# A change to a kernel

A Trainium2 kernel in raw Bass. Each change is traced through the code before it is run; then its result is given, and at the end why.

## The inputs

The reference program's inputs, by name, type and shape:

~~~text
x: float32 [12500, 64]
src: int32 [200000]
dst: int32 [200000]
edge_attr_16: float32 [200000, 16]
edge_attr_32: float32 [200000, 32]
edge_weight: float32 [200000]
L1_gnn_u: float32 [16, 1]
L1_gnn_W1: float32 [97, 128]
L1_gnn_b1: float32 [128]
L1_gnn_W2: float32 [128, 64]
L1_gnn_b2: float32 [64]
L2_gnn_W1: float32 [64, 64]
L2_gnn_b1: float32 [64]
L2_gnn_W2: float32 [64, 64]
L2_gnn_b2: float32 [64]
L3_gnn_W_node: float32 [64, 64]
L3_gnn_W_edge: float32 [16, 4]
L3_gnn_attn_src: float32 [4, 16]
L3_gnn_attn_dst: float32 [4, 16]
L3_gnn_ln_gamma: float32 [64]
L3_gnn_ln_beta: float32 [64]
~~~

## The kernel

This version passes the check below. Parts that the changes do not touch are left out, as marked.

~~~python
import concourse.bass as bass
from concourse import mybir
from contextlib import ExitStack
P = 128
N_NODES, N_EDGES, D = 12500, 200000, 64
KN = -(-N_NODES // P)
NP = KN * P
J = 16
Q = 4
NB = -(-N_EDGES // (P * 2 * J))
L = NB * 2 * J
R = 4
NBLK = 2 * NB
CHUNKS = tuple((c, min(c + P, L)) for c in range(0, L, P))
TURNS, REST = NBLK // R, NBLK % R
EP = P * L
E32, E16, HEADS, HID = 32, 16, 4, 128
HD = D // HEADS
LOW = 128
HIGH = NP // LOW
TW = D + E32 + 1
W01 = D + 2 * E32
W3 = D + HEADS
W3S = D + 2 * HEADS
HS = HD + 1
GT = 4
PARTS = ((0, 28), (28, 56), (56, 84), (84, KN))
# ... lines 28 to 33 left out
ADDED = {
    "state": 2 * NB, "stored0": 16 * NB, "stored1": 16 * NB,
# ... lines 36 to 39 left out
    "lifted": NBLK,
    "onehots": 2 * NB, "onehots_used": 2 * NB, "flag": 1, "flagrow": 1, "chain": (J - 1) * NBLK,
}
PASSES, CONVS = ("src", "c1", "c2", "at"), ("c1", "c2", "at")
ORDER = dict.fromkeys(ADDED, PASSES)
ORDER.update(dict.fromkeys((*(f"gathered{r}" for r in range(R)), "table", "table_out", "chain"),
                           CONVS))
ORDER["lifted"] = ("c1", "c2")
ORDER.update(dict.fromkeys(("onehots", "onehots_used"), ("dst", "src")))
ORDER.update(dict.fromkeys(("flag", "flagrow"), ("dst", "src")))
def upto(stage, name):
    return ORDER[name].index(stage) * ADDED[name]
# ... lines 52 to 65 left out
NORM_STEPS = ("centre", "square", "var", "scale")
# ... lines 67 to 78 left out
class Steps:
# ... lines 80 to 83 left out
    def done(self, ins):
        ins.then_inc(self.sem, 1)
# ... lines 86 to 93 left out
def program(nc, a, out):
    with ExitStack() as ctx:
        def sb(name, shape, dt=f32):
            return ctx.enter_context(nc.sbuf_tensor(name, shape, dt))
        def ps(name, shape):
            return ctx.enter_context(nc.psum_tensor(name, shape, f32))
# ... lines 100 to 104 left out
        adst_at_start = dram("adst_at_start", (EP, HEADS))
# ... lines 106 to 110 left out
        table = {"c1": dram("table_c1", (NP, D)), "c2": dram("table_c2", (NP, D)),
                 "at": dram("table_at", (NP, W3))}
        adst_table = dram("adst_table", (NP, HEADS))
        bound = {(o, w): dram(f"{w}_{o}", (HIGH, LOW)) for o in ("src", "dst") for w in ("start", "end")}
        x = sb("x", [P, KN * D])
        hrows = sb("hrows", [P, KN * W3])
# ... lines 117 to 120 left out
        digits = {(o, w): sb(f"{w}_{o}", [P, L + J], bf16) for o in ("src", "dst") for w in ("hi", "lo")}
        same_dst = sb("same_dst", [P, L])
# ... lines 123 to 132 left out
        conv_rows = hrows[:, KN * HEADS:KN * HEADS + KN * D]
        before = sb("before", [P, P])
        after = sb("after", [P, P])
# ... lines 136 to 140 left out
        nstart = {o: sb(f"nstart_{o}", [P, KN]) for o in ("src", "dst")}
        nend = {o: sb(f"nend_{o}", [P, KN]) for o in ("src", "dst")}
        has = {o: sb(f"has_{o}", [P, KN]) for o in ("src", "dst")}
        end_i = {o: sb(f"end_i_{o}", [P, KN], i32) for o in ("src", "dst")}
# ... lines 145 to 148 left out
        flagrow = {o: sb(f"flagrow_{o}", [P, P]) for o in ("src", "dst")}
# ... lines 150 to 159 left out
        first_end = {o: sb(f"first_end_{o}", [P, 1]) for o in ("src", "dst")}
        fix_from = {o: sb(f"fix_from_{o}", [P, 1], i32) for o in ("src", "dst")}
        fix_to = {o: sb(f"fix_to_{o}", [P, 1], i32) for o in ("src", "dst")}
        fix_tmp = sb("fix_tmp", [P, 2])
        fix_rows = sb("fix_rows", [P, W01])
        fix_exp = sb("fix_exp", [P, 2 * HEADS])
# ... lines 166 to 176 left out
        wedge = sb("wedge", [P, J // 2 * HEADS])
# ... lines 178 to 182 left out
        first_adst = sb("first_adst", [P, HEADS])
# ... lines 184 to 188 left out
        def carve(tensor, parts, dt=f32):
            at, got = 0, {}
            for name, size in parts:
                got[name] = tensor[:, at:at + size]
                at += size
            assert at <= tensor.shape[1], at
            return got
        cut = carve(arena_b, [("onehot", 2 * J * (LOW + HIGH) // 2), *((f"rows{r}", J * TW) for r in range(R)),
# ... lines 197 to 204 left out
        hi_in = [cut[f"hi{h}"].bitcast(bf16)[0:HIGH, :] for h in range(2)]
        early = carve(arena_a, [("zeros", J * D), ("ih", Q * HIGH // 2), ("il", Q * LOW // 2),
                                ("xs0", J * D), ("xs1", J * D), ("xb0", J * D), ("xb1", J * D),
                                ("ids0", J * P), ("ids1", J * P), ("hi_t1", J * P)])
        ranking = carve(hrows, [("snap0", J * LOW), ("snap1", J * LOW), ("hi_t0", J * P)])
# ... lines 210 to 215 left out
        hi_turned = early["hi_t1"].bitcast(bf16)[:, 0:len(CHUNKS) * P]
        zeros = early["zeros"]
        xs = [early[f"xs{h}"].rearrange("p (j f) -> p j f", f=D) for h in range(2)]
        xb = [early[f"xb{h}"].rearrange("p (j f) -> p j f", f=D) for h in range(2)]
        iota_hi = early["ih"].bitcast(bf16).rearrange("p (n t) -> p n t", t=Q)
        iota_lo = early["il"].bitcast(bf16).rearrange("p (n t) -> p n t", t=Q)
        def in_groups(table):
            return table.rearrange("p (g n) t -> p g n t", g=1).to_broadcast([P, J // Q, table.shape[1], Q])
        def spread(digit, n):
            return digit.rearrange("p (g o t) -> p g o t", o=1, t=Q).to_broadcast([P, J // Q, n, Q])
        def one(onehot, k):
            return onehot[:, k // Q, :, k % Q]
        late = carve(hrows, [(f"tb{h}", J * TW) for h in range(R)])
# ... lines 229 to 253 stand in the diff
                S[name] = sem(name)
            return S[name]
        mrep = chunk_max_t[:, 0:W3S]
        work = carve(arena_b, [("t0", GT * P), ("t1", GT * P), ("r0", GT * P), ("r1", GT * P),
                               ("y", PK * D), ("y1", PK * D), ("s", PK * D), ("adst", KN * HEADS), ("e", PK * HEADS)])
        block = ctx.enter_context(nc.Block())
        def by_head(rows3):
            return rows3[:, :, 0:W3].rearrange("p k (c d) -> p k c d", d=HS)
        def slots(name):
            return late[name].rearrange("p (c j) -> p c j", j=J + 1)
        def rows_of(dram_ap, w):
            return dram_ap[0:EP, :].rearrange("(p l) w -> p (l w)", p=P)
# ... lines 266 to 270 left out
        def _(sp):
            src_v = a["src"].rearrange("(p l) -> p l", p=P)
            dst_v = a["dst"].rearrange("(p l) -> p l", p=P)
# ... lines 274 to 285 left out
            sp.dma_start(rows_of(adst_at_start, HEADS).rearrange("p (n z) -> p n z", n=7),
                         bf(zeros[:, 0:L * HEADS // 7], 7)).then_inc(s("zeroed"), 16)
            for g, rows_g in states.items():
# ... lines 289 to 303 left out
            for two in range(2):
                half = slice(two * D, (two + 1) * D)
                sp.dma_start(wc["c1"][half, half], a["L2_W1"]).then_inc(wl, 16)
                sp.dma_start(wc["c2"][half, half], a["L2_W2"]).then_inc(wl, 16)
                sp.dma_start(wc["at"][half, half], a["W_node"]).then_inc(wl, 16)
                sp.dma_start(bc1[half, :], col(a["L2_b1"])).then_inc(wl, 16)
            sp.dma_start(bc2[:, :], rep(a["L2_b2"])).then_inc(wl, 16)
            sp.wait_ge(s("wedge_zero"), 1)
            for j in range(J // 2):
                sp.dma_start(wedge[j * E16:(j + 1) * E16, j * HEADS:(j + 1) * HEADS], a["W_edge"])\
# ... lines 314 to 320 left out
            for to, held in ((ids_rows, ids_turned), (hi_rows, hi_turned)):
                sp.dma_start(to[0:whole, :].rearrange("(c t) p -> t c p", t=P),
                             held[:, 0:whole].rearrange("t (c p) -> t c p", p=P)).then_inc(s("ids_out"), 16)
                sp.dma_start(to[whole:L, :], held[0:rest, whole:whole + P]).then_inc(s("ids_out"), 16)
            for n, o in enumerate(("dst", "src")):
# ... lines 326 to 343 left out
            for n in range(NBLK):
# ... lines 345 to 355 left out
            load_a32(NBLK - 1)
            for n in range(NBLK, NBLK + R):
# ... lines 358 to 366 left out
            def body(i, blocks=R, more=True):
                for h in range(blocks):
                    if more:
                        if later(i) or h >= 2:
                            sp.wait_ge(s("state"), i * R + h - 1)
# ... lines 372 to 374 left out
            def write_src(b, h):
                sp.wait_ge(s("state"), b + 1)
# ... lines 377 to 388 left out
            def write(i, h, g, w):
                sp.wait_ge(s("state"), upto(g, "state") + i * 2 + h + 1)
# ... lines 391 to 397 left out
            for g, w in (("c1", D), ("c2", D), ("at", W3S)):
                tw = W3 if g == "at" else D
                for p in range(len(PARTS)):
                    c0, c1 = columns(p)
                    sp.wait_ge(s("table"), upto(g, "table") + p + 1)
# ... lines 403 to 406 left out
                if g == "at":
                    sp.dma_start(adst_table.rearrange("(p k) w -> p (k w)", p=P), work["adst"])\
                      .then_inc(s("adst_table_out"), 16)
                    sp.wait_ge(s("adst_scattered"), 16 * KN)
                    sp.dma_start(arena_b[:, 0:L * HEADS], rows_of(adst_at_start, HEADS))\
# ... lines 412 to 415 left out
                if g == "at":
                    for n in range(3):
                        load_a16(n)
                    for n in range(NBLK):
                        write(n // 2, n % 2, g, w)
                        if n + 3 < NBLK:
# ... lines 422 to 432 left out
        def _(pool):
# ... lines 434 to 454 left out
            first_ends("dst", dst_i[:, 1:2])
            for n in range(NBLK):
# ... lines 457 to 464 left out
            def node_states(g, w, o):
                for h in range(2):
                    pool.wait_ge(s(f"stored{h}"), upto(g, f"stored{h}") + 16 * NB)
                pool.indirect_dma_start(out=fix_rows[:, 0:w], out_offset=None, in_=states[g],
                                        in_offset=AT(ap=fix_from[o][:, 0:1], axis=0)).then_inc(s("fix_in"), 16)
                pool.wait_ge(s("chunk_end"), upto(g, "chunk_end") + 1)
                pool.wait_ge(s("fixed"), upto(g, "fixed") + 1)
# ... lines 472 to 474 left out
                pool.wait_ge(s("fix_out"), upto(g, "fix_out") + 16)
# ... lines 476 to 486 left out
            for g, w in (("c1", D), ("c2", D), ("at", W3)):
                if g == "at":
                    for p in range(len(PARTS)):
                        pool.wait_ge(s("table"), upto("at", "table") + p + 1)
                        for k in range(*columns(p)):
                            pool.indirect_dma_start(out=adst_at_start, out_offset=AT(ap=start_i[:, k:k + 1], axis=0),
                                                    in_=work["adst"][:, k * HEADS:(k + 1) * HEADS], in_offset=None,
                                                    bounds_check=EP - 1, oob_is_err=False)\
                                .then_inc(s("adst_scattered"), 16)
                    pool.wait_ge(s("adst_table_out"), 16)
                    pool.indirect_dma_start(out=first_adst[:, :], out_offset=None, in_=adst_table,
                                            in_offset=AT(ap=dst_i[:, 1:2], axis=0))\
                        .then_inc(s("first_adst_in"), 16)
                pool.wait_ge(s("table_out"), upto(g, "table_out") + 16 * len(PARTS))
# ... lines 501 to 507 stand in the diff
                    for k in range(J):
                        pool.indirect_dma_start(out=gb[r][:, k * w:(k + 1) * w], out_offset=None, in_=table[g],
                                                in_offset=AT(ap=src_i[:, n * J + k:n * J + k + 1], axis=0))\
                            .then_inc(s(f"gathered{r}"), 16)
                node_states(g, W3S if g == "at" else D, "dst")
        roots = [0]
        def rstd(act, p):
            c0, c1 = columns(p)
            roots[0] += 1
            act.wait_ge(s("var"), roots[0])
            act.activation(stat2[:, c0:c1], stat2[:, c0:c1], ACT.Sqrt).then_inc(s("root"), 1)
        def turned_act(act, g, p, i):
            n, rows_in, q = turned_size(g, p, i), (3 * E32 if g == "mlp" else P), (FIRST[g, p] + i) % 2
            act.wait_ge(s("turned"), FIRST[g, p] + i + 1)
            to, got = work[f"t{q}"][0:rows_in, 0:n * P], bank[1 + q][0:rows_in, 0:n * P]
            if g == "c2":
                ins = act.activation(to, got, ACT.Relu, bias=bc1[:, 0:1])
            else:
                ins = act.activation(to, got, ACT.Copy)
            ins.then_inc(s("group_t"), 1)
        def hidden_act(act, p, i):
            n, at = groups(p)[i][1], FIRST_MLP["mlp", p] + i
            act.wait_ge(s("mlp_hid"), at + 1)
            act.activation(work[f"r{at % 2}"][:, 0:n * P], bank[3 + at % 2][:, 0:n * P], ACT.Relu, bias=b1[:, 0:1])\
# ... lines 532 to 535 left out
        def lift(act, g):
            for n in range(NBLK):
                h, r = n % 2, n % R
                act.wait_ge(s(f"gathered{r}"), upto(g, f"gathered{r}") + (n // R + 1) * (16 * J))
                if n >= 2:
                    act.wait_ge(s("state"), upto(g, "state") + n - 1)
                for m in range(2):
                    ins = act.activation(lifted_rows[h][m][:, :], gb[r][:, m * 512:(m + 1) * 512], ACT.Copy)
                ins.then_inc(s("lifted"), 1)
        def attention_act(act):
            def mask_of(n):
                act.activation(msk[n % 2][:, 0:HEADS * (J + 1)].rearrange("p (c j) -> p c j", j=J + 1)[:, :, 1:J + 1],
                               bf(same_dst[:, n * J:(n + 1) * J], HEADS), ACT.Copy).then_inc(s("at_mask"), 1)
            def edges_turned(n):
                act.wait_ge(s("edges_turned"), n + 1)
                if n >= 2:
                    act.wait_ge(s("edges_scored"), n - 1)
                act.activation(a16t[n % 2], p_turned[n % 2], ACT.Copy).then_inc(s("edges_t"), 1)
            act.wait_ge(s("at_begun"), 1)
            mask_of(0)
            edges_turned(0)
            for n in range(NBLK):
                if n + 1 < NBLK:
                    if n:
                        act.wait_ge(s("at_args"), n)
                    mask_of(n + 1)
# ... lines 562 to 570 stand in the diff
            act.wait_ge(s("at_fix_args"), 1)
            act.activation(fix_exp[:, :], fix_exp[:, :], ACT.Exp).then_inc(s("at_fix_exp"), 1)
        @block.scalar
        def _(act):
            for c, (t0, t1) in enumerate(CHUNKS):
                w = t1 - t0
                act.wait_ge(s("ids_spread"), 2 * c + 1)
                act.activation(ids_turned[0:w, c * P:(c + 1) * P], bank[1 + c % 3][0:w, 0:P], ACT.Copy)\
                    .then_inc(s("ids_copied"), 1)
                act.wait_ge(s("ids_spread"), 2 * c + 2)
                act.activation(hi_turned[0:w, c * P:(c + 1) * P], bank[4 + c % 3][0:w, 0:P], ACT.Copy)\
                    .then_inc(s("ids_copied"), 1)
            act.wait_ge(s("w_loaded"), 16)
            act.activation(decay[:, :], decay[:, :], ACT.Exp, scale=-1.0).then_inc(s("decay_ready"), 1)
            def snapped(n):
                act.wait_ge(s("hist_added"), n + 1)
                for q in range(J // Q):
                    ins = act.activation(snap[n % 2][:, q * Q * LOW:(q + 1) * Q * LOW], hist4[q], ACT.Copy)
                ins.then_inc(s("snap_ready"), 1)
            def hi_t_of(n):
# ... lines 591 to 594 left out
                act.activation(hi_t[n % 2], digit, ACT.Relu, bias=ones[0:HIGH, 0:1], scale=-1.0)\
# ... lines 596 to 598 left out
            for n in range(NBLK):
                if n + 1 < NBLK:
# ... lines 601 to 604 left out
                for k in range(J):
# ... lines 606 to 608 left out
                    ins = act.activation(rows[n % R][:, k, 0:D], xb[n % 2][:, k, :], ACT.Copy, scale=decay[:, t:t + 1])
                ins.then_inc(s("scaled"), 1)
# ... lines 611 to 638 left out
        def _(pe):
            for n, o in enumerate(("dst", "src")):
                if n == 0:
                    pe.wait_ge(s("consts"), 1)
                    pe.wait_ge(s("ids_ready"), 1)
                    for c, (t0, t1) in enumerate(CHUNKS):
                        if c >= 3:
                            pe.wait_ge(s("ids_copied"), 2 * (c - 3) + 2)
                        pe.matmul(bank[1 + c % 3][0:t1 - t0, 0:P], src_f[:, t0:t1], ident[:, :], start=True, stop=True,
                                  is_transpose=True).then_inc(s("ids_spread"), 1)
                        pe.matmul(bank[4 + c % 3][0:t1 - t0, 0:P], digits["src", "hi"][:, t0:t1], ident_b[:, :],
# ... lines 650 to 653 left out
                streams = 1 if o == "dst" else J
                if o == "dst":
# ... lines 656 to 659 left out
                def body(i):
                    for h in range(2):
                        pe.wait_ge(s("onehots"), upto(o, "onehots") + i * 2 + h + 1)
                        for k in range(J):
                            last = pe.matmul(hist[k % streams], one(oh_hi[h], k), one(oh_lo[h], k), start=False, stop=False)
                        last.then_inc(s("onehots_used"), 1)
                turns(pe, body)
                if o == "dst":
                    last = pe.matmul(hist[0], zero_b[:, 0:HIGH], zero_b[:, 0:LOW], start=False, stop=True)
                else:
                    for q in range(J // Q):
                        last = pe.matmul(hist4[q], zero_b[:, 0:HIGH], bf(zero_b[:, 0:LOW], Q), start=False, stop=True)
                last.then_inc(s("hist_ready"), 1)
# ... lines 673 to 675 left out
                if o == "dst":
# ... lines 677 to 680 left out
            for q in range(J // Q):
                last = pe.matmul(hist4[q], ident[0:HIGH, 0:HIGH], bases[:, q * Q * LOW:(q + 1) * Q * LOW], start=True,
                                 stop=True)
            last.then_inc(s("hist_added"), 1)
            for n in range(NBLK):
# ... lines 686 to 688 left out
                for k in range(J):
                    last = pe.matmul(hist[k], one(oh_hi[h], k), one(oh_lo[h], k), start=False, stop=True,
                                     skip_group_check=True)
                last.then_inc(s("hist_added"), 1)
                pe.wait_ge(s("hi_t_ready"), n + 1)
                for q in range(J // Q):
                    if n:
                        pe.wait_ge(s("selected"), (n - 1) * (J // Q) + q + 1)
                    for k in range(q * Q, (q + 1) * Q):
                        at = slice(k * P, (k + 1) * P)
                        last = pe.matmul(p_cnt[q][:, k % Q * P:(k % Q + 1) * P], hi_t[h][:, at], snap[h][:, at],
                                         start=True, stop=True)
                    last.then_inc(s("counted"), 1)
            def flagrow_src():
                pe.wait_ge(s("flag"), upto("src", "flag") + 1)
                pe.matmul(p_small[:, 128:256], ones[:, :], diag[:, :], start=True, stop=True)\
                  .then_inc(s("flagrow"), 1)
            def carries(g, w):
                pe.wait_ge(s("chunk_end"), upto(g, "chunk_end") + 1)
# ... lines 708 to 714 left out
                pe.wait_ge(s("carry_t"), upto(g, "carry_t") + 1)
# ... lines 716 to 724 left out
            def turn_group(g, p, i):
# ... lines 726 to 729 left out
                for t in range(n):
                    rows_in = source(g, c0 + t * (1 if g == "mlp" else 2))
                    last = pe.matmul(bank[1 + q][0:rows_in.shape[1], t * P:(t + 1) * P], rows_in, ident[:, :],
                                     start=True, stop=True, is_transpose=True)
                last.then_inc(s("turned"), 1)
            def dense(g, p):
# ... lines 736 to 738 left out
                for i in range(len(groups(p))):
# ... lines 740 to 742 left out
                    if g == "mlp":
                        m = FIRST_MLP[g, p] + i
                        pe.matmul(bank[3 + m % 2][:, 0:n * P], w1[:, :], turned, start=True, stop=True)\
# ... lines 746 to 753 left out
                    for t in range(n):
                        w_out = w.shape[1]
                        last = pe.matmul(bank[5 + at % 2][:, t * w_out:(t + 1) * w_out], turned[:, t * P:(t + 1) * P], w[:, :],
                                         start=True, stop=True)
                    last.then_inc(s("prod"), 1)
# ... lines 759 to 769 left out
            half = J // 2 * E16
            def turn_edges(n):
# ... lines 772 to 775 left out
                for m in range(2):
                    last = pe.matmul(p_turned[h][:, m * P:(m + 1) * P], a16[h][:, m * half:(m + 1) * half], ident[:, :],
                                     start=True, stop=True, is_transpose=True)
                last.then_inc(s("edges_turned"), 1)
            pe.wait_ge(s("at_begun"), 1)
            pe.wait_ge(s("wedge_in"), 16 * (J // 2))
            for n in range(NBLK):
# ... lines 783 to 786 left out
                for m in range(2):
                    last = pe.matmul(p_score[n % 2][:, m * J // 2 * HEADS:(m + 1) * J // 2 * HEADS],
                                     a16t[n % 2][:, m * P:(m + 1) * P], wedge[:, :], start=True, stop=True)
                last.then_inc(s("edges_scored"), 1)
            carries("at", W3S)
        @block.vector
        def _(v):
            chain = [0]
            def link(ins):
                chain[0] += 1
                ins.then_inc(s("v_chain"), 1)
                v.wait_ge(s("v_chain"), chain[0])
# ... lines 799 to 819 left out
            for o, ids in (("dst", dst_i[:, 1:L + 1]), ("src", src_in)):
                link(v.tensor_scalar(t_i, ids, LOW - 1, None, ALU.bitwise_and))
                link(v.tensor_copy(digits[o, "lo"][:, 0:L], t_i))
                link(v.tensor_scalar(t_i, ids, -LOW, None, ALU.bitwise_and))
                link(v.tensor_copy(digits[o, "hi"][:, 0:L], t_i))
                for w in ("hi", "lo"):
                    link(v.memset(digits[o, w][:, L:L + J], 0.0))
# ... lines 827 to 829 left out
            link(v.tensor_tensor(same_dst[:, :], dst_i[:, 1:L + 1], dst_i[:, 0:L], ALU.is_equal))
# ... lines 831 to 848 left out
            def of_dst():
                link(v.tensor_tensor(degree[:, :], nend["dst"][:, :], nstart["dst"][:, :], ALU.subtract))
                link(v.tensor_scalar(degree[:, :], degree[:, :], 1.0, None, ALU.add))
                tell("degree_ready")
                link(v.tensor_scalar(tmpk[:, :], has["dst"][:, :], -NOWHERE, NOWHERE, ALU.mult, ALU.add))
                link(v.tensor_tensor(tmpk[:, :], tmpk[:, :], nstart["dst"][:, :], ALU.add))
# ... lines 855 to 857 left out
                link(v.tensor_tensor(flag[:, :], flag[:, :], same_dst[:, 0:1], ALU.mult))
# ... lines 859 to 861 left out
                v.wait_ge(s("flagrow"), upto("dst", "flagrow") + 1)
                link(v.tensor_copy(flagrow["dst"][:, :], p_small[:, 128:256]))
            for n, o in enumerate(("dst", "src")):
                def body(i):
                    for h in range(2):
                        if later(i):
                            v.wait_ge(s("onehots_used"), upto(o, "onehots_used") + i * 2 + h - 1)
# ... lines 869 to 871 left out
                        v.tensor_tensor(oh_hi[h], in_groups(iota_hi), spread(digits[o, "hi"][:, at], HIGH), ALU.is_equal)
                        v.tensor_tensor(oh_lo[h], in_groups(iota_lo), spread(digits[o, "lo"][:, at], LOW), ALU.is_equal)\
# ... lines 874 to 878 left out
                if o == "dst":
# ... lines 880 to 900 left out
                if o == "dst":
                    of_dst()
            def onehots_of(n):
                h, at = n % 2, slice(n * J, (n + 1) * J)
                v.tensor_tensor(oh_hi[h], in_groups(iota_hi), spread(digits["src", "hi"][:, at], HIGH), ALU.is_equal)
                v.tensor_tensor(oh_lo[h], in_groups(iota_lo), spread(digits["src", "lo"][:, at], LOW), ALU.is_equal)\
# ... lines 907 to 911 left out
            def stage_a(n, q):
                h = n % 2
                for k in range(q * Q, (q + 1) * Q):
                    t = n * J + k
                    old = xb[h][:, k - 1, :] if k else xb[1 - h][:, J - 1, :] if n else first_row[:, :]
                    if t:
                        v.wait_ge(s("v_tiles"), t)
                    v.scalar_tensor_tensor(out=xb[h][:, k, :], in0=old, scalar=same_dst[:, t:t + 1],
# ... lines 920 to 943 left out
            for n in range(NBLK + 1):
                if n < NBLK:
# ... lines 946 to 950 left out
                for q in range(J // Q):
                    if n < NBLK:
# ... lines 953 to 957 left out
                if n + 1 < NBLK:
# ... lines 959 to 961 left out
            fix_index("dst", same_dst[:, 0:1])
# ... lines 963 to 968 left out
            WS = D + E32
# ... lines 970 to 973 left out
            def caps(h, step):
                if step == 0:
# ... lines 976 to 978 left out
            for ins in same_src(0, edge_ends[:, 0:1]):
                link(ins)
            link(caps(0, 0))
            link(caps(0, 1))
            def body(i, blocks=R):
                c2.turn(i)
                for h in range(blocks):
# ... lines 986 to 989 left out
                    if later(i) or h:
                        v.wait_ge(s("state"), i * R + h)
                    for k in range(J):
                        new = st[q][:, k * W01:(k + 1) * W01]
                        if k:
                            old = st[q][:, (k - 1) * W01:k * W01]
                        elif not later(i) and h == 0:
                            old = chunk_end[:, :]
                        else:
                            old = st[1 - q][:, (J - 1) * W01:J * W01]
# ... lines 1000 to 1009 left out
                        xk = c2.done(v.scalar_tensor_tensor(out=new[:, 0:WS], in0=old[:, 0:WS],
# ... lines 1011 to 1014 left out
                        ins = v.scalar_tensor_tensor(out=new[:, WS:W01], in0=old[:, WS:W01],
                                                     scalar=cap_blk[:, q, k:k + 1],
                                                     in1=tb[h][:, k, D:WS], op0=ALU.min, op1=ALU.max)
                        if k < J - 1:
                            mk = c2.done(ins)
                        else:
                            ins.then_inc(s("state"), 1)
                assert blocks < R or c2.k == c2.per, (c2.k, c2.per)
            turns(v, body, NB * 2 // R)
            body(NB * 2 // R, 2)
            def chunk_ends(g, w):
                v.wait_ge(s("state"), upto(g, "state") + NB * 2)
# ... lines 1027 to 1035 left out
            v.wait_ge(s("flagrow"), upto("src", "flagrow") + 1)
            v.wait_ge(s("end_t"), upto("src", "end_t") + 1)
            link(v.tensor_copy(flagrow["src"][:, :], p_small[:, 128:256]))
# ... lines 1039 to 1047 left out
            v.wait_ge(s("carry"), upto("src", "carry") + 1)
# ... lines 1049 to 1069 left out
            def norm_step(step, p, y3, z3):
                c0, c1 = columns(p)
                s3 = local("s", p)
                mean, var = stat1[:, c0:c1], stat2[:, c0:c1]
                if step == "centre":
                    link(v.tensor_reduce(mean, y3, AX.X, ALU.add))
                    link(v.tensor_scalar(mean, mean, 1.0 / D, None, ALU.mult))
                elif step == "square":
                    link(v.tensor_tensor(z3, y3, bc(mean, D), ALU.subtract))
                    link(v.tensor_tensor(s3, z3, z3, ALU.mult))
                elif step == "var":
                    link(v.tensor_reduce(var, s3, AX.X, ALU.add))
# ... lines 1082 to 1088 left out
            def layer_norm(p, y3, z3):
                for step in NORM_STEPS:
                    norm_step(step, p, y3, z3)
# ... lines 1092 to 1095 left out
            link(v.tensor_tensor(tmpk[:, :], nend["src"][:, :], nstart["src"][:, :], ALU.subtract))
# ... lines 1097 to 1100 left out
            def take_group(g, p, i, to_rows):
                (c0, n), at = groups(p)[i], FIRST[g, p] + i
                v.wait_ge(s("prod"), at + 1)
                to_rows(c0, n, bank[5 + at % 2][:, 0:n * D]).then_inc(s("out_read"), 1)
# ... lines 1105 to 1121 left out
            def in_heads(c0, n, prod):
                to = hrows[:, c0 * W3:(c0 + n) * W3].rearrange("p (t c) -> p t c", c=W3)
                return v.tensor_copy(by_head(to)[:, :, :, 0:HD], prod.rearrange("p (t c d) -> p t c d", c=HEADS, d=HD))
# ... lines 1125 to 1133 left out
            def after_mlp(p, step):
                y3 = local("y1" if p % 2 else "y", p)
                if step == "centre":
                    link(v.tensor_tensor(y3, y3, part(x, p), ALU.add))
                norm_step(step, p, y3, part(x, p))
                if step == "scale":
                    tell("rows_made")
            def beside_takes(steps, g, p, to_rows):
                for i in range(max(len(steps), len(groups(p)))):
                    if i < len(steps):
                        do, p_of, step = steps[i]
                        do(p_of, step)
# ... lines 1146 to 1148 left out
            def before_mlp(p, step):
                norm_step(step, p, part(x, p), part(x, p))
            last = len(PARTS) - 1
            from_src(0)
            for p in range(len(PARTS)):
                steps = [(after_mlp, p - 1, step) for step in NORM_STEPS if p]
                steps += [(before_mlp, p, step) for step in NORM_STEPS]
                beside_takes(steps, "mlp", p, add_bias(p))
                if p < last:
                    from_src(p + 1)
                    if p:
                        take("c1", p - 1, by_dinv)
                        tell("table")
                else:
                    beside_takes([(after_mlp, p, step) for step in NORM_STEPS], "c1", p - 1, by_dinv)
# ... lines 1164 to 1217 stand in the diff
                for n in range(NBLK):
                    h = n % 2
                    if n >= 2:
                        v.wait_ge(s(f"stored{h}"), upto(g, f"stored{h}") + 16 * (n // 2))
                    if n:
                        v.wait_ge(s("state"), upto(g, "state") + n)
                    v.wait_ge(s("lifted"), upto(g, "lifted") + n + 1)
                    for k in range(J):
                        new = lifted_rows[h][k * D // 512][:, k * D % 512:k * D % 512 + D]
                        if k:
                            old = st[h][:, (k - 1) * D:k * D]
                            v.wait_ge(s("chain"), chained)
                        elif n == 0:
                            old = chunk_end[:, 0:D]
                        else:
                            old = st[1 - h][:, (J - 1) * D:J * D]
                        e = n * J + k
                        ins = v.scalar_tensor_tensor(out=st[h][:, k * D:(k + 1) * D], in0=old,
                                                     scalar=same_dst[:, e:e + 1],
                                                     in1=new, op0=ALU.mult, op1=ALU.add)
                        if k < J - 1:
                            ins.then_inc(s("chain"), 1)
                            chained += 1
                        else:
                            ins.then_inc(s("state"), 1)
                assert chained == upto(g, "chain") + ADDED["chain"]
                chunk_ends(g, D)
                tell("chunk_end")
                v.wait_ge(s("end_t"), upto(g, "end_t") + 1)
                link(v.tensor_tensor_scan(chunk_in_t[0:D, 1:P + 1], flagrow["dst"][0:D, :], p_small[0:D, 0:P], 0.0,
                                          ALU.mult, ALU.add))
                tell("carry_t")
                v.wait_ge(s("carry"), upto(g, "carry") + 1)
                link(v.tensor_copy(chunk_in[:, 0:D], p_small[:, 384:384 + D]))
                v.wait_ge(s("fix_in"), upto(g, "fix_in") + 16)
                link(v.tensor_tensor(fix_rows[:, 0:D], fix_rows[:, 0:D], chunk_in[:, 0:D], ALU.add))
                tell("fixed")
            def conv_nodes(g, p):
                nodes_in(g, p)
# ... lines 1257 to 1268 stand in the diff
                conv_nodes("c1", p)
                tell("rows_made")
                take("c2", p, by_dinv)
                tell("table")
            conv("c2")
            v.wait_ge(s("table_out"), upto("at", "table_out"))
            for p in range(len(PARTS)):
                conv_nodes("c2", p)
                xp, rows3 = part(x, p), part(conv_rows, p)
                link(v.tensor_tensor(rows3, rows3, every(bc2, p), ALU.add))
                link(v.scalar_tensor_tensor(out=xp, in0=rows3, scalar=0.0, in1=xp, op0=ALU.max, op1=ALU.add))
                layer_norm(p, xp, xp)
                tell("rows_made")
                take("at", p, in_heads)
                rows3 = part(hrows, p, W3)
                pr = local("s", p)
                pr4 = pr.rearrange("p k (c d) -> p k c d", d=HD)
                for wv, to in ((asrc_w, by_head(rows3)[:, :, :, HD]), (adst_w, part(work["adst"], p, HEADS))):
                    wv_all = wv[:, :].rearrange("p (o c d) -> p o c d", o=1, c=HEADS).to_broadcast(pr4.shape)
                    link(v.tensor_tensor(pr4, by_head(rows3)[:, :, :, 0:HD], wv_all, ALU.mult))
                    link(v.tensor_reduce(to, pr4, AX.X, ALU.add))
                tell("table")
            v.wait_ge(s("adst_in"), 16)
            v.wait_ge(s("first_adst_in"), 16)
            adst = arena_b[:, 0:L * HEADS]
            adst_h = adst.rearrange("p (l c) -> p c l", c=HEADS)
            for hd in range(HEADS):
                link(v.tensor_tensor_scan(adst_h[:, hd, :], same_dst[:, :], adst_h[:, hd, :],
                                          first_adst[:, hd:hd + 1], ALU.mult, ALU.add))
            link(v.memset(late["mx"], 0.0))
            for h in range(2):
# ... lines 1300 to 1326 stand in the diff
                    v.wait_ge(s("at_mask"), n + 1)
                    v.tensor_tensor_scan(late["fw"], msk[h][:, 0:slot_count], late["lk"], 0.0, ALU.mult, ALU.max)\
                        .then_inc(s("score"), 1)
                elif step == 5:
                    v.wait_ge(s("score"), n * 5 + 4)
                    v.tensor_tensor_scan(late["mx"][:, ::-1], msk[h][:, 1:slot_count + 1][:, ::-1],
                                         late["fw"][:, ::-1], 0.0, ALU.mult, ALU.max).then_inc(s("score"), 1)
                elif step == 6:
                    v.wait_ge(s("score"), n * 5 + 5)
# ... lines 1336 to 1363 stand in the diff
            tell("chunk_end")
            v.wait_ge(s("end_t"), upto("at", "end_t") + 2)
            fr = flagrow["dst"][0:W3S, :]
            pm, psum_t = p_small[0:W3S, 256:384], p_small[0:W3S, 0:P]
            mo = chunk_max_t[0:W3S, :]
            t1, t2 = chunk_t1[0:W3S, :], chunk_t2[0:W3S, :]
            link(v.memset(chunk_max_t[:, 0:1], 0.0))
            link(v.tensor_tensor_scan(mo[:, 1:P + 1], fr, pm, 0.0, ALU.mult, ALU.max))
            link(v.tensor_tensor(t1, fr, mo[:, 0:P], ALU.mult))
            link(v.tensor_tensor(t1, t1, mo[:, 1:P + 1], ALU.subtract))
            link(v.tensor_tensor(t2, pm, mo[:, 1:P + 1], ALU.subtract))
            tell("at_chunk_args")
# ... lines 1376 to 1380 left out
            v.wait_ge(s("carry"), upto("at", "carry") + 2)
            link(v.tensor_copy(chunk_in[:, 0:W3], p_small[:, 384:384 + W3]))
            link(v.tensor_copy(chunk_in[:, W3:W3S], p_small[:, W3:W3S]))
            v.wait_ge(s("fix_in"), upto("at", "fix_in") + 16)
            e_state, e_carry = fix_exp[:, 0:HEADS], fix_exp[:, HEADS:2 * HEADS]
            link(v.tensor_tensor(chunk_end[:, 0:HEADS], fix_rows[:, W3:W3S], chunk_in[:, W3:W3S], ALU.max))
            link(v.tensor_tensor(e_state, fix_rows[:, W3:W3S], chunk_end[:, 0:HEADS], ALU.subtract))
            link(v.tensor_tensor(e_carry, chunk_in[:, W3:W3S], chunk_end[:, 0:HEADS], ALU.subtract))
            tell("at_fix_args")
            v.wait_ge(s("at_fix_exp"), 1)
            for t, e in ((fix_rows, e_state), (chunk_in, e_carry)):
                sums = t[:, 0:W3].rearrange("p (c d) -> p c d", d=HS)
                link(v.tensor_tensor(sums, sums, bc(e, HS), ALU.mult))
            link(v.tensor_tensor(fix_rows[:, 0:W3], fix_rows[:, 0:W3], chunk_in[:, 0:W3], ALU.add))
            tell("fixed")
            for p in range(len(PARTS)):
                nodes_in("at", p)
                got, y, xp = gathered(W3S, p), local("y", p), part(x, p)
                inv = local("e", p, HEADS)
                link(v.tensor_scalar(inv, by_head(got)[:, :, :, HD], 1e-8, None, ALU.add))
                link(v.reciprocal(inv, inv))
                sums = by_head(got)[:, :, :, 0:HD]
                inv4 = inv.rearrange("p k (c o) -> p k c o", o=1).to_broadcast(sums.shape)
                link(v.tensor_tensor(sums, sums, inv4, ALU.mult))
                link(v.tensor_tensor(y.rearrange("p k (c d) -> p k c d", d=HD), sums,
                                     by_head(part(hrows, p, W3))[:, :, :, 0:HD], ALU.add))
# ... lines 1407 to 1412 left out
_NAMES = {
    "x": "x", "src": "src", "dst": "dst", "a16": "edge_attr_16", "a32": "edge_attr_32", "w": "edge_weight",
# ... lines 1415 to 1419 left out
def kernel(**inputs):
# ... lines 1421 to 1425 left out
    for short, name in _NAMES.items():
        v = np.asarray(inputs[name])
        rows_padded = {"x": NP, "src": EP, "dst": EP, "a16": EP, "a32": EP, "w": EP}.get(short)
        if rows_padded:
            full = np.full((rows_padded,) + v.shape[1:], N_NODES if short in ("src", "dst") else 0, v.dtype)
# ... lines 1431 to 1439 left out
~~~

## The check

Each version is built for the chip and then run in the instruction-level simulator with its race detector on. The run must end, and the outputs must be finite and agree with the reference within bounds. A version can fail by a data race, a semaphore race, a deadlock, NaN or inf, wrong values, a read of memory that it has not written, or a refusal by the build. The simulator fills memory that was never written with NaN and refuses most reads of bytes that still belong to an earlier tile. The race detector takes semaphore waits and drains, with what follows from them, as order. Queue order serves between TensorE's matmuls and transposes, except in the row-tile case below; on another engine it does not order a compute instruction's write after an earlier compute instruction's read, whatever the distance. It also counts as data races, when nothing orders them, two engines on one PSUM bank and 32-partition quadrant, reads included; two matmuls from different row tiles of one tiling mode into one bank and quadrant; and two Pool instructions in which different Q7 cores both read or both write the same 16 partitions, the cores being counted from each operand's start partition. A wait on an engine's compute instruction covers its earlier compute instructions. Most reads of SBUF or PSUM bytes last written under another tensor's name are refused, padding included.

## Change 1, to the kernel above

~~~diff
--- before.py
+++ after.py
@@ -229,25 +229,26 @@
         tb = [late[f"tb{h}"].rearrange("p (j f) -> p j f", f=TW) for h in range(R)]
         late = carve(arena_a, [("st0", J * W01), ("st1", J * W01), *((f"g{r}", J * W3) for r in range(R)),
                                ("a16_0", J * E16), ("a16_1", J * E16), ("a16t0", J * E16), ("a16t1", J * E16),
-                               ("sc0", J * HEADS), ("sc1", J * HEADS), ("lk", HEADS * (J + 1)),
-                               ("fw", HEADS * (J + 1)), ("mx", HEADS * (J + 1)), ("df", HEADS * (J + 1)),
-                               ("ex", HEADS * (J + 1)), ("msk0", HEADS * (J + 1) + 1),
+                               ("sc", J * HEADS), ("mx", HEADS * (J + 1)), ("df", HEADS * (J + 1)), ("msk0", HEADS * (J + 1) + 1),
                                ("msk1", HEADS * (J + 1) + 1), ("tmp", W3)])
         st = [late[f"st{h}"] for h in range(2)]
         gb = [late[f"g{r}"] for r in range(R)]
         msk = [late[f"msk{h}"] for h in range(2)]
-        run = {2 ** level: digits[o, w][:, :].bitcast(f32)[:, 0:NBLK * J // 2].rearrange("p (n k) -> p n k", k=J // 2)
-               for level, (o, w) in ((1, ("dst", "hi")), (2, ("dst", "lo")), (3, ("src", "hi")))}
         a16 = [late[f"a16_{h}"] for h in range(2)]
         a16t = [late[f"a16t{h}"] for h in range(2)]
-        bank = [ps(f"bank{n}", [P, 512]) for n in range(8)]
+        banks = ps("banks", [P, 8 * 512])
+        bank = [banks[:, n * 512:(n + 1) * 512] for n in range(8)]
         hist4 = [bank[q][0:HIGH, :] for q in range(J // Q)]
         hist = [hist4[k // Q][:, k % Q * LOW:(k % Q + 1) * LOW] for k in range(J)]
         p_cnt = [bank[J // Q + q] for q in range(J // Q)]
         p_small = bank[7]
         lifted_rows = [[bank[2 * h], bank[2 * h + 1]] for h in range(2)]
         p_turned = [bank[1 + h][:, 0:J * E16] for h in range(2)]
-        p_score = [bank[3 + h][:, 0:J * HEADS] for h in range(2)]
+        p_score = [bank[3 + 4 * h][:, 0:J * HEADS] for h in range(2)]
+        late |= carve(bank[0], [("ex", HEADS * (J + 1))])
+        late |= carve(banks[:, 4 * 512:7 * 512], [("raw", J * W3), ("scp", J * HEADS), ("scq", J * HEADS),
+                                                  ("lk", HEADS * (J + 1)), ("fw", HEADS * (J + 1))])
+        weighed_rows = late["raw"].rearrange("p (j w) -> p j w", w=W3)
         S = {}
         def s(name):
             if name not in S:
@@ -501,7 +502,7 @@
                 pool.wait_ge(s("src_held"), 16)
                 for n in range(NBLK):
                     if n >= R and g == "at":
-                        pool.wait_ge(s("state"), upto(g, "state") + n - R + 1)
+                        pool.wait_ge(s("weighed"), n - R + 1)
                     elif n >= R:
                         pool.wait_ge(s("lifted"), upto(g, "lifted") + n - R + 1)
                     r = n % R
@@ -562,9 +563,6 @@
                     edges_turned(n + 1)
                 act.wait_ge(s("at_args"), n + 1)
                 act.activation(late["ex"], late["df"], ACT.Exp).then_inc(s("at_exp"), 1)
-                g3 = gb[n % R].rearrange("p (j w) -> p j w", w=W3)
-                act.activation(by_head(g3)[:, :, :, HD], slots("df")[:, :, 1:J + 1].rearrange("p c j -> p j c"),
-                               ACT.Exp).then_inc(s("at_exp"), 1)
             act.wait_ge(s("at_chunk_args"), 1)
             act.activation(chunk_t1[0:W3S, :], chunk_t1[0:W3S, :], ACT.Exp).then_inc(s("at_chunk_exp"), 1)
             act.activation(chunk_t2[0:W3S, :], chunk_t2[0:W3S, :], ACT.Exp).then_inc(s("at_chunk_exp"), 1)
@@ -1164,54 +1162,6 @@
                     tell("table")
             take("c1", last, by_dinv)
             tell("table")
-            halves_joined = {"first": 0, "second": 0}
-            def sums_of(n, raw, carried, made, scored=None):
-                e, half = n * J, J // 2
-                def join(k, old, scalar, first):
-                    return v.scalar_tensor_tensor(out=made[:, k, :], in0=old, scalar=scalar, in1=raw[:, k, :] if first else made[:, k, :],
-                                                  op0=ALU.mult, op1=ALU.add)
-                def joined(which, ins):
-                    halves_joined[which] += 1
-                    ins.then_inc(s(f"joined_{which}"), 1)
-                def after_half(which):
-                    v.wait_ge(s(f"joined_{which}"), halves_joined[which])
-                def pairs(ks):
-                    for k in ks:
-                        last = join(k, raw[:, k - 1, :], same_dst[:, e + k:e + k + 1], True)
-                    return last
-                def level(span, ks):
-                    for k in ks:
-                        if k // span % 2:
-                            last = join(k, made[:, k // span * span - 1, :],
-                                        run[span][:, n, k // (2 * span) * span + k % span:][:, 0:1], k % span == 0)
-                    return last
-                def score(step):
-                    if scored:
-                        score_step(scored, step)
-                first, second = range(half), range(half, J)
-                joined("first", join(0, carried, same_dst[:, e:e + 1], True))
-                joined("second", pairs(range(half + 1, J, 2)))
-                pairs(range(3, half, 2))
-                score(1)
-                after_half("first")
-                joined("first", join(1, made[:, 0, :], same_dst[:, e + 1:e + 2], True))
-                after_half("second")
-                joined("second", level(2, second))
-                score(2)
-                after_half("first")
-                joined("first", level(2, first))
-                after_half("second")
-                joined("second", level(4, second))
-                score(3)
-                after_half("first")
-                joined("first", level(4, first))
-                score(4)
-                after_half("second")
-                after_half("first")
-                level(half, range(half, half + 4))
-                score(5)
-                level(half, range(half + 4, J)).then_inc(s("state"), 1)
-                score(6)
             def conv(g):
                 link(v.memset(chunk_end[:, :], 0.0))
                 chained = upto(g, "chain")
@@ -1257,12 +1207,6 @@
                 rows3 = part(conv_rows, p)
                 link(v.tensor_tensor(rows3, gathered(D, p), rows3, ALU.add))
                 link(v.tensor_tensor(rows3, rows3, per_node(dinv, p, D), ALU.mult))
-            for span, product in run.items():
-                uppers = same_dst[:, :].rearrange("p (m two k) -> p m two k", two=2, k=span)[:, :, 1, :]
-                to = product.rearrange("p n (m k) -> p (n m) k", k=span)
-                link(v.tensor_copy(to, uppers))
-                for k in range(1, span):
-                    link(v.tensor_tensor(to[:, :, k], to[:, :, k], to[:, :, k - 1], ALU.mult))
             conv("c1")
             v.wait_ge(s("table_out"), upto("c2", "table_out"))
             for p in range(len(PARTS)):
@@ -1300,27 +1244,27 @@
                 link(v.memset(msk[h], 0.0))
             tell("at_begun")
             link(v.memset(chunk_end[:, :], 0.0))
-            lk, mx, df = slots("lk"), slots("mx"), slots("df")
-            of_edges = [slots(w)[:, :, 1:J + 1].rearrange("p c j -> p j c") for w in ("lk", "mx", "ex")]
-            lk_e, mx_e, ex_e = of_edges
+            lk, mx = slots("lk"), slots("mx")
+            lk_e, mx_e, ex_e = [slots(w)[:, :, 1:J + 1].rearrange("p c j -> p j c") for w in ("lk", "mx", "ex")]
             slot_count = HEADS * (J + 1)
             def score_step(n, step):
                 h, r = n % 2, n % R
-                sc3 = late[f"sc{h}"].rearrange("p (j c) -> p j c", c=HEADS)
+                sc, scp, scq = [late[w].rearrange("p (j c) -> p j c", c=HEADS) for w in ("sc", "scp", "scq")]
                 g3 = gb[r].rearrange("p (j w) -> p j w", w=W3)
                 if step == 0:
                     v.wait_ge(s("edges_scored"), n + 1)
-                    v.tensor_tensor(late[f"sc{h}"], p_score[h], adst[:, n * J * HEADS:(n + 1) * J * HEADS], ALU.add)\
+                    v.tensor_tensor(late["scp"], p_score[h], adst[:, n * J * HEADS:(n + 1) * J * HEADS], ALU.add)\
                         .then_inc(s("scores_read"), 1)
                 elif step == 1:
                     v.tensor_copy(lk[:, :, 0:1], mx[:, :, J:J + 1]).then_inc(s("score"), 1)
                 elif step == 2:
                     v.wait_ge(s("scores_read"), n + 1)
                     v.wait_ge(s(f"gathered{r}"), upto("at", f"gathered{r}") + (n // R + 1) * (16 * J))
-                    v.tensor_tensor(sc3, sc3, by_head(g3)[:, :, :, HD], ALU.add).then_inc(s("score"), 1)
+                    v.tensor_tensor(sc, scp, by_head(g3)[:, :, :, HD], ALU.add)
+                    v.tensor_tensor(scq, scp, by_head(g3)[:, :, :, HD], ALU.add).then_inc(s("score"), 1)
                 elif step == 3:
                     v.wait_ge(s("score"), n * 5 + 2)
-                    v.scalar_tensor_tensor(out=lk_e, in0=sc3, scalar=0.2, in1=sc3, op0=ALU.mult, op1=ALU.max)\
+                    v.scalar_tensor_tensor(out=lk_e, in0=scq, scalar=0.2, in1=sc, op0=ALU.mult, op1=ALU.max)\
                         .then_inc(s("score"), 1)
                 elif step == 4:
                     v.wait_ge(s("score"), n * 5 + 3)
@@ -1336,28 +1280,43 @@
                     v.tensor_tensor(late["df"], late["lk"], late["mx"], ALU.subtract).then_inc(s("at_args"), 1)
             for step in range(7):
                 score_step(0, step)
+            chained = upto("at", "chain")
             for n in range(NBLK):
-                h, r = n % 2, n % R
+                h, r, e = n % 2, n % R, n * J
                 g3 = gb[r].rearrange("p (j w) -> p j w", w=W3)
                 s3 = st[h][:, 0:J * W3S].rearrange("p (j w) -> p j w", w=W3S)
                 ahead = n + 1 < NBLK
                 if n >= 2:
                     v.wait_ge(s(f"stored{h}"), upto("at", f"stored{h}") + 16 * (n // 2))
                 v.tensor_copy(s3[:, :, W3:W3S], mx_e)
-                v.wait_ge(s("at_exp"), n * 2 + 2)
+                v.wait_ge(s("at_exp"), n + 1)
                 carried = chunk_end[:, 0:W3] if n == 0 else st[1 - h][:, (J - 1) * W3S:(J - 1) * W3S + W3]
                 if n:
                     v.wait_ge(s("state"), upto("at", "state") + n)
                 v.tensor_tensor(late["tmp"].rearrange("p (c d) -> p c d", d=HS),
                                 carried.rearrange("p (c d) -> p c d", d=HS),
                                 slots("ex")[:, :, 0:1].to_broadcast([P, HEADS, HS]), ALU.mult)
-                hview = by_head(g3)[:, :, :, 0:HD]
-                v.tensor_tensor(hview, hview, ex_e.rearrange("p j (c o) -> p j c o", o=1)
+                v.tensor_copy(by_head(weighed_rows)[:, :, :, HD], ex_e)
+                v.tensor_tensor(by_head(weighed_rows)[:, :, :, 0:HD], by_head(g3)[:, :, :, 0:HD],
+                                ex_e.rearrange("p j (c o) -> p j c o", o=1)
                                 .to_broadcast([P, J, HEADS, HD]), ALU.mult).then_inc(s("weighed"), 1)
                 if ahead:
                     score_step(n + 1, 0)
                 v.wait_ge(s("weighed"), n + 1)
-                sums_of(n, g3, late["tmp"], s3[:, :, 0:W3], n + 1 if ahead else None)
+                for k in range(J):
+                    if k:
+                        v.wait_ge(s("chain"), chained)
+                    ins = v.scalar_tensor_tensor(out=s3[:, k, 0:W3], in0=s3[:, k - 1, 0:W3] if k else late["tmp"],
+                                                 scalar=same_dst[:, e + k:e + k + 1], in1=weighed_rows[:, k, :],
+                                                 op0=ALU.mult, op1=ALU.add)
+                    if k < J - 1:
+                        ins.then_inc(s("chain"), 1)
+                        chained += 1
+                    else:
+                        ins.then_inc(s("state"), 1)
+                    if ahead and k % 2 and k < 12:
+                        score_step(n + 1, k // 2 + 1)
+            assert chained == upto("at", "chain") + ADDED["chain"]
             chunk_ends("at", W3S)
             link(v.tensor_copy(mrep[:, 0:W3].rearrange("p (c d) -> p c d", d=HS), bc(chunk_end[:, W3:W3S], HS)))
             link(v.tensor_copy(mrep[:, W3:W3S], chunk_end[:, W3:W3S]))
~~~

### Trace

1. The hunks.
- Hunk 1: the `late` carve of `arena_a` loses `sc0`, `sc1`, `lk`, `fw`, `ex` and gains `sc`. `run` goes. Eight PSUM tensors become slices of one `banks` [P, 4096]. `p_score` moves from banks 3, 4 to 3, 7. `ex` moves to bank 0; `raw`, `scp`, `scq`, `lk`, `fw` to banks 4 to 6.
- Hunk 2: the Pool "at" gather waits on `weighed` in place of `state`.
- Hunk 3: ACT's second Exp, into `gb`, goes; `at_exp` counts one per block.
- Hunks 4, 5: `sums_of` and the filling of `run` go.
- Hunk 6: score steps 0, 2, 3 use `scp`, `scq`, `sc`.
- Hunk 7: `weighed_rows`, a serial chain on `chain`, score steps at odd k.

2. Sizes. NB = ceil(200000/4096) = 49, NBLK = 98, W3 = 68, HS = 17. In fp32 columns from the start of bank 4: `raw` 0..1088, `scp` 1088..1152, `scq` 1152..1216, `lk` 1216..1284, `fw` 1284..1352, within 1536. So `raw` spans banks 4, 5, 6, and the other four lie in bank 6. `banks` is 16384 bytes per partition, all of PSUM, as before. The `late` carve of `arena_a` shrinks.

3. Operand legality. The Trainium skill's page "PSUM — Partial Sum Buffer" allows VectorE one tensor input from PSUM and 4-byte writes. Step 0: `p_score` PSUM, `adst` SBUF. Step 2: `scp` PSUM, `g3` SBUF. Step 3: `scq` PSUM, `sc` SBUF. Step 4: `msk` SBUF, `lk` PSUM. Step 5: `msk` SBUF, `fw` PSUM. Step 6: `lk` PSUM, `mx` SBUF. `tmp`: `carried` SBUF, `ex` PSUM. Weighing: `g3` SBUF, `ex_e` PSUM. Chain: `weighed_rows` is the only PSUM input. All are fp32. No matmul output crosses a bank. The writes of `weighed_rows` cross banks; the one-bank limit is stated for matmul, and the page "SBUF — State Buffer" records VectorE PSUM writes stepping into the next bank of the same partition.

4. Bank 0: can ACT's write of `ex` meet VectorE's reads? ACT writes block n+1 after `at_args` n+2, raised by step 6, which VectorE issues at k = 11 of block n, after the three reads of `ex`. A wait on step 6 covers them. The reads follow `v.wait_ge(s("at_exp"), n + 1)`: 1 at n = 0, 98 at n = 97, against 98 increments. Closed.

5. Banks 3 and 7. Bank 3 keeps its old use. Bank 7 is also `p_small`. Earlier uses in c2 end before `tell("at_begun")`, which PE waits on. The last odd block, 97, is read by `score_step(97, 0)` inside block 96; PE's `carries("at")` waits on `chunk_end`, told after the loop. PE's wait before rewriting `p_score[n % 2]` (lines 783 to 786) is left out. Banks 4 to 6 have only VectorE as user in this phase; their earlier PE users precede `take("at", ...)`, which waits on `prod`.

6. The Pool wait. `weighed` counts n+1 after block n's weighing. Gather n = 4 into `gb[0]` waits for 1. Readers of `gb[0]` for block 0 are step 2 and the weighing, both at or before that increment. The chain no longer reads `g3`, and ACT no longer writes it. At n = 97 the wait is 94 of 98. Safe.

7. The `chain` count. `ORDER["chain"]` holds "at", so the start is 2·15·98 = 2940. Block 0, k = 0 raises 2941, and k = 1 waits for 2941. The total 1470 equals `ADDED["chain"]`. Odd k below 12 give steps 1 to 6 at k = 1, 3, 5, 7, 9, 11. The `score` counts: steps 1 to 5 give 5n+1 to 5n+5, matching the waits 5n+2 to 5n+5. No wait is left unmet.

8. Same-engine writes after reads. The check does not take VectorE queue order for these, so each needs a wait that covers the earlier read, or an explicit drain.
- `raw` and `tmp` in block n, read by the chain of n−1: `wait_ge(s("state"), upto + n)` covers k = 15 and earlier.
- `scp` for n+1, last read in step 2 at k = 3 of block n−1: the same `state` wait precedes it.
- `sc`, `scq` at k = 3 of block n, last read in step 3 of the block before: covered likewise.
- `lk` slot 0 in step 1, last read by steps 4 and 6 one block earlier: covered by `state`.
- `mx` in step 5: its readers are the copy into `s3` (before the `weighed` wait), step 1 (before the wait on `score` 5n+4) and the earlier step 6.
- `df` in step 6 of n+1, read by ACT's Exp of n: `at_exp` n+1 was waited at the top.
- Block 0 has no `state` wait. The prologue's steps 0 to 6 are covered through `at_exp` 1, which follows `at_args` 1. Then `score_step(1, 0)` rewrites `scp` safely.

9. Reads after writes. `sc` is written without an increment, but `scq`'s write follows and raises `score`; step 3 waits for 5n+2, covering both. `tmp`, the copy of `ex_e` and the weighing all precede the `weighed` increment waited before k = 0. The copy and the weighing write disjoint columns of each 17-wide head. `carried` follows the `state` wait. Step 1 reads `mx[:, :, J]` written by step 5 a block earlier, long covered; the first reads the linked memset.

10. First writes under the new names. `lk`: slot 0 by step 1, slots 1 to 16 by step 3, before step 4. `fw`: whole, by step 4. `ex`: whole, by ACT. `raw`: columns 0..16 and 16 of four heads give all 68. All PSUM bytes now carry the single name `banks`. `msk` is memset in place; `mx` too.

11. Waits lost with `sums_of`: `joined_first`, `joined_second`, and its `state` increment, which the chain's k = 15 replaces, once per block. The `stored{h}` wait before writing `s3` stays. The `run` block had only links; `conv("c1")` starts with its own link.

12. Values. The old second Exp put exp(df) of edge slots into column HD; the copy of `ex_e` puts the same value there. Step 3 forms max(0.2·scq, sc) with scq = sc. The chain gives s_k = same_dst·s_(k−1) + row_k, the recurrence the tree computed, differing only in rounding order.

13. Stale PSUM state. Do matmuls accumulate onto VectorE data? The score matmuls use `start=True`. PE's carries in lines 708 to 724 are left out and target `p_small`, as the printed reads show.

14. Weighing. No printed line gives a race, an unmet wait or an illegal operand. The riskiest new accesses are ACT's `ex` write in bank 0, closed by `act.wait_ge(s("at_args"), n + 1)` and `v.wait_ge(s("at_exp"), n + 1)`, and the earlier refill of `gb`, closed by `pool.wait_ge(s("weighed"), n - R + 1)`. Some doubt rests on the bank-crossing writes and the left-out PE waits. The version is expected to pass.

Verdict before the run: it passes the check (chance of passing: 72 in 100).

### Result

The version passed the check. It also gave the right result on a Trainium2 chip.

## Why change 1 passed

A near version failed with a data race:

~~~text
PsumBankConflict: PSUM bank conflict (core 0): DVE READ(banks) and the earlier Activation WRITE(banks) both use PSUM bank 0, partitions 0-31, and nothing orders them: the earlier instruction is Activation instruction #2717 and engine DVE is only synchronized with Activation instructions through #2716.
Prior Instruction I-26691 : ACT Activation out=[dt.float32@banks_set+398:[[4096, 128], [17, 4], [1, 16]]] in=[dt.float32@same_dst_set+16:[[1568, 128], [0, 4], [1, 16]], 0, 1, 0] func=ActivationFunctionType.Copy  update:S[at_mask]++1
[cut]
~~~

From that version to this one (the hunks that bear on the fault; 2 others are left out):

~~~diff
--- before.py
+++ after.py
@@ -230,8 +230,9 @@
         late = carve(arena_a, [("st0", J * W01), ("st1", J * W01), *((f"g{r}", J * W3) for r in range(R)),
                                ("a16_0", J * E16), ("a16_1", J * E16), ("a16t0", J * E16), ("a16t1", J * E16),
-                               ("sc0", J * HEADS), ("sc1", J * HEADS), ("lk", HEADS * (J + 1)),
-                               ("fw", HEADS * (J + 1)), ("df", HEADS * (J + 1)), ("tmp", W3)])
+                               ("sc", J * HEADS), ("mx", HEADS * (J + 1)), ("df", HEADS * (J + 1)), ("msk0", HEADS * (J + 1) + 1),
+                               ("msk1", HEADS * (J + 1) + 1), ("tmp", W3)])
         st = [late[f"st{h}"] for h in range(2)]
         gb = [late[f"g{r}"] for r in range(R)]
+        msk = [late[f"msk{h}"] for h in range(2)]
         a16 = [late[f"a16_{h}"] for h in range(2)]
         a16t = [late[f"a16t{h}"] for h in range(2)]
@@ -244,9 +245,9 @@
         lifted_rows = [[bank[2 * h], bank[2 * h + 1]] for h in range(2)]
         p_turned = [bank[1 + h][:, 0:J * E16] for h in range(2)]
-        p_score = [bank[3][:, h * 256:h * 256 + J * HEADS] for h in range(2)]
-        weighed_rows = banks[:, 4 * 512:4 * 512 + J * W3].rearrange("p (j w) -> p j w", w=W3)
-        late |= carve(bank[0], [("scp0", J * HEADS), ("scp1", J * HEADS), ("sl", J * HEADS), ("mx", HEADS * (J + 1)),
-                                ("ex", HEADS * (J + 1)), ("msk0", HEADS * (J + 1) + 1), ("msk1", HEADS * (J + 1) + 1)])
-        msk = [late[f"msk{h}"] for h in range(2)]
+        p_score = [bank[3 + 4 * h][:, 0:J * HEADS] for h in range(2)]
+        late |= carve(bank[0], [("ex", HEADS * (J + 1))])
+        late |= carve(banks[:, 4 * 512:7 * 512], [("raw", J * W3), ("scp", J * HEADS), ("scq", J * HEADS),
+                                                  ("lk", HEADS * (J + 1)), ("fw", HEADS * (J + 1))])
+        weighed_rows = late["raw"].rearrange("p (j w) -> p j w", w=W3)
         S = {}
         def s(name):
@@ -552,11 +553,7 @@
                     act.wait_ge(s("edges_scored"), n - 1)
                 act.activation(a16t[n % 2], p_turned[n % 2], ACT.Copy).then_inc(s("edges_t"), 1)
-            def score_scaled(n):
-                act.wait_ge(s("score"), n * 5 + 2)
-                act.activation(late["sl"], late[f"sc{n % 2}"], ACT.Copy, scale=0.2).then_inc(s("scores_scaled"), 1)
             act.wait_ge(s("at_begun"), 1)
             mask_of(0)
             edges_turned(0)
-            score_scaled(0)
             for n in range(NBLK):
                 if n + 1 < NBLK:
@@ -1267,8 +1261,9 @@
                     v.wait_ge(s("scores_read"), n + 1)
                     v.wait_ge(s(f"gathered{r}"), upto("at", f"gathered{r}") + (n // R + 1) * (16 * J))
-                    v.tensor_tensor(sc3, scp3, by_head(g3)[:, :, :, HD], ALU.add).then_inc(s("score"), 1)
+                    v.tensor_tensor(sc, scp, by_head(g3)[:, :, :, HD], ALU.add)
+                    v.tensor_tensor(scq, scp, by_head(g3)[:, :, :, HD], ALU.add).then_inc(s("score"), 1)
                 elif step == 3:
-                    v.wait_ge(s("scores_scaled"), n + 1)
-                    v.tensor_tensor(lk_e, sc3, late["sl"].rearrange("p (j c) -> p j c", c=HEADS), ALU.max)\
+                    v.wait_ge(s("score"), n * 5 + 2)
+                    v.scalar_tensor_tensor(out=lk_e, in0=scq, scalar=0.2, in1=sc, op0=ALU.mult, op1=ALU.max)\
                         .then_inc(s("score"), 1)
                 elif step == 4:
~~~

The risk lies in putting score buffers into PSUM. The check, like the Trainium skill's page "PSUM — Partial Sum Buffer", forbids two engines on one bank and quadrant at once, even at different columns. Here bank 0 holds only `ex`. ACT writes it after `act.wait_ge(s("at_args"), n + 1)`, raised by step 6, which follows VectorE's three reads of the previous `ex`. VectorE reads it after `v.wait_ge(s("at_exp"), n + 1)`. `msk0` and `msk1` stay in `arena_a`, and during attention banks 4 to 6 see only VectorE.

The near version carved `msk0` and `msk1` into bank 0 beside `scp0`, `scp1`, `sl`, `mx` and `ex`. `msk1` starts at 3·64 + 2·68 + 69 = 397, so slot 1 is `banks_set+398`. With `same_dst_set+16`, I-26691 is `mask_of(1)`. VectorE is only synchronized with Activation instructions through #2716, so nothing orders its read after that write. The read is not named. It is likely step 3 reading `sl` after `scores_scaled`, whose increment comes from `score_scaled(0)`, the ACT instruction just before, matching #2716. The same unwaited `mask_of(1)` stands in the passing kernel, where it writes SBUF bytes that VectorE reads only after `at_mask` reaches 2. Message and page agree.

The trace in hindsight. Step 4 decided it, ordering ACT and VectorE on bank 0, with step 3 placing `msk` in SBUF and step 6 closing the refill of `gb`. The trace never tested `mask_of` itself, which the near version shows to be the sensitive write. Step 8 left out the rewrites of `fw` and of `lk` slots 1 to 16; the `state` wait covers them, and in block 0, which has no `state` wait, the wait on `at_exp` does. Step 5 rested on PE's left-out wait before rewriting `p_score`, and step 13 on the left-out carries. The pass settles both for the check. The right result on the chip settles the doubt about the bank-crossing writes of `weighed_rows` for that run.

To carry over. When working buffers move from SBUF into PSUM, list for each bank every engine that touches it in that phase, and check that each cross-engine pair is ordered by a semaphore, disjoint columns included. Look first at run-ahead writes whose increment the other engine has not yet waited for when it next touches the bank.
